# A change to a kernel

A Trainium2 kernel in raw Bass. Each change is traced through the code before it is run; then its result is given, and at the end why.

## The inputs

From the reference program:

~~~python
kernel_name = 'mk_xattn_ffn_d4_seqx_r8_d6fe4b'
~~~

The reference program's inputs, by name, type and shape:

~~~text
x: float32 [16, 56, 128]
ctx_1024: float32 [16, 1500, 128]
mask_BxS2_bk0: bool [16, 1500]
L0_xattn_Wq: float32 [128, 128]
L0_ffn_Wg: float32 [128, 8]
L0_ffn_bg: float32 [8]
L0_ffn_W1: float32 [8, 128, 512]
L0_ffn_b1: float32 [8, 512]
L0_ffn_W2: float32 [8, 512, 128]
L0_ffn_b2: float32 [8, 128]
L1_xattn_Wq1: float32 [128, 128]
L1_xattn_Wk1: float32 [128, 128]
L1_xattn_Wv1: float32 [128, 128]
L1_xattn_Wq2: float32 [128, 128]
L1_xattn_Wk2: float32 [128, 128]
L1_xattn_Wv2: float32 [128, 128]
L1_xattn_fc1_w: float32 [128, 128]
L1_xattn_fc1_b: float32 [128]
L1_xattn_fc2_w: float32 [128, 128]
L1_xattn_fc2_b: float32 [128]
L1_xattn_ln1_g: float32 [128]
L1_xattn_ln1_b: float32 [128]
L1_xattn_ln2_g: float32 [128]
L1_xattn_ln2_b: float32 [128]
L1_xattn_ln3_g: float32 [128]
L1_xattn_ln3_b: float32 [128]
L1_ffn_w_gate: float32 [384, 128]
L1_ffn_w_up: float32 [384, 128]
L1_ffn_w_down: float32 [128, 384]
L2_xattn_Wq: float32 [128, 1024]
L2_xattn_bq: float32 [1024]
L2_xattn_Wv: float32 [128, 1024]
L2_xattn_bv: float32 [1024]
L2_xattn_Wfc: float32 [1152, 128]
L2_xattn_bfc: float32 [128]
L2_xattn_gamma: float32 [128]
L2_xattn_beta: float32 [128]
L2_ffn_Win: float32 [128, 64]
L2_ffn_bin_: float32 [64]
L2_ffn_W1: float32 [64, 16]
L2_ffn_b1: float32 [64, 16]
L2_ffn_W2: float32 [64, 16]
L2_ffn_b2: float32 [64]
L2_ffn_Wout: float32 [64, 128]
L2_ffn_bout: float32 [128]
L3_xattn_W_Q: float32 [128, 128]
L3_xattn_b_Q: float32 [128]
L3_xattn_W_K: float32 [128, 128]
L3_xattn_b_K: float32 [128]
L3_xattn_W_V: float32 [128, 128]
L3_xattn_b_V: float32 [128]
L3_xattn_W_O: float32 [128, 128]
L3_xattn_b_O: float32 [128]
L3_ffn_router_w: float32 [128, 8]
L3_ffn_w1: float32 [8, 128, 512]
L3_ffn_b1: float32 [8, 512]
L3_ffn_w2: float32 [8, 512, 128]
L3_ffn_b2: float32 [8, 128]
L3_ffn_gamma: float32 [8, 128]
L3_ffn_beta: float32 [8, 128]
~~~

## The kernel

This version passes the check below. Parts that the changes do not touch are left out, as marked.

~~~python
from contextlib import ExitStack
import numpy as np
import concourse.bass as bass
from concourse import mybir
F32 = mybir.dt.float32
F32R = mybir.dt.float32r
I32 = mybir.dt.int32
U8 = mybir.dt.uint8
ALU = mybir.AluOpType
ACT = mybir.ActivationFunctionType
X_AXIS = mybir.AxisListType.X
XY_AXES = mybir.AxisListType.XY
BATCH, TOK, D = 16, 56, 128
PAIRS = BATCH // 2
HALF = 64
# ... lines 16 to 21 stand in the diff
ROWS = HEADS * TOK
TILES = BATCH * ROWS // 128
BATCH_TILES = ROWS // 128
EXPERTS, FF = 8, 512
FCHUNKS = FF // 128
FFN1 = 384
# ... lines 28 to 34 left out
SET_ROWS = HEADS // SETS * TOK
VCOLS = 17
# ... lines 37 to 55 left out
def run_steps(eng, total, lag, unroll, step, peeled=0):
    first = -(-lag // unroll) * unroll
    loops = (total - first) // unroll - peeled
    for n in range(first):
        step(n, n % unroll, n)
    if loops > 0:
        with eng.Fori(first // unroll, first // unroll + loops) as i:
            for u in range(unroll):
                step(i * unroll + u, u, None)
    for n in range(first + max(loops, 0) * unroll, total + lag):
        step(n, n % unroll, n)
def live(known, lag, total):
    return known is None or lag <= known < total + lag
class Stack:
# ... lines 70 to 72 left out
    def sem(self, ctx, name):
        sem = ctx.enter_context(self.nc.semaphore(f"{self.stage}_{name}"))
# ... lines 75 to 90 left out
    def sb(self, ctx, name, shape, dt=F32):
        return ctx.enter_context(self.nc.sbuf_tensor(f"{self.stage}_{name}", shape, dt))
def rsqrt(v, chain, out, var, eps, w):
    ve, half, y2, tt = w[0], w[1], w[2], w[3]
    v.tensor_scalar(half, var, eps, -0.5, ALU.add, ALU.mult)
# ... lines 96 to 98 left out
    for _ in range(3):
        chain(v.tensor_tensor(y2, out, out, ALU.mult))
        chain(v.tensor_tensor(tt, y2, half, ALU.mult))
        chain(v.scalar_tensor_tensor(out=out, in0=tt, scalar=1.5, in1=out, op0=ALU.add, op1=ALU.mult))
def layer_norm(v, chain, dst, src, w, eps, ready=None):
    stats, mv, rstd, work = w
    for t in range(PAIRS):
        last = v.bn_stats(stats[:, t, :], src[:, t, :])
    chain(last)
    for t in range(PAIRS):
        last = v.bn_aggr(mv[:, t, :], stats[:, t, :])
    chain(last)
    rsqrt(v, chain, rstd[:, :], mv[:, :, 1], eps, [work[:, k, :] for k in range(4)])
    for t in range(PAIRS):
        last = v.tensor_scalar(dst[:, t, :], src[:, t, :], mv[:, t, 0:1], rstd[:, t:t + 1],
                               ALU.subtract, ALU.mult)
        if ready is not None and t % (PAIRS // 2) == PAIRS // 2 - 1:
            last.then_inc(ready, 1)
    if ready is None:
        chain(last)
    else:
        v.wait_ge(ready, 2)
class Kernel(Stack):
# ... lines 122 to 172 left out
    def local_attention(self, stage, self_keys, load_ahead=None):
        nc, t = self.nc, self.t
        self.stage = stage
        X, XN, ident, blockm, PS = self.X, self.XN, self.ident, self.blockm, self.PS
        scale = 1.0 / np.sqrt(8.0) if self_keys else 1.0 / np.sqrt(float(D))
        with ExitStack() as ctx:
            XT = self.sb(ctx, "XT", [128, PAIRS, 128])
# ... lines 180 to 182 left out
            S = self.sb(ctx, "S", [128, PAIRS, 128])
# ... lines 184 to 192 left out
            (w_in, c_in, c_zero, fold_ps, fold_in, xn_ready, xt_ps, xt_in, qt_ps, qt_in, e_ps, s_ready,
             p_ready, p_done, pt_ps, pt_in, o_ps, o_in, z_ps, step, cnt_in, len_ps) = (
                self.sem(ctx, n) for n in (
                    "w_in", "c_in", "c_zero", "fold_ps", "fold_in", "xn_ready", "xt_ps", "xt_in",
# ... lines 197 to 201 left out
            def _(sp):
# ... lines 203 to 209 left out
                else:
# ... lines 211 to 215 left out
                    for par in range(2):
                        sp.dma_start(C[HALF * par:HALF * par + TOK, :, :], cv[par, 0:TOK]).then_inc(c_in, 16)
                        sp.dma_start(KT[:, :, par, 0:TOK], tv[par, :, :, 0:TOK]).then_inc(c_in, 16)
            @block.tensor
            def _(pe):
# ... lines 221 to 233 left out
                if not self_keys:
                    pe.wait_ge(c_in, 64)
                for k in range(2):
                    pe.wait_ge(qt_in, k + 1)
                    for j in range(4):
                        keys = (XT[:, 4 * k + j, :] if self_keys
# ... lines 240 to 252 left out
                for k in range(2):
# ... lines 254 to 257 left out
                    mm.then_inc(o_ps, 1)
# ... lines 259 to 265 left out
            def _(act):
# ... lines 267 to 279 left out
                for k in range(2):
                    act.wait_ge(o_ps, k + 1)
                    act.copy(flat(OT)[:, 512 * k:512 * k + 512], PS[:, 2 + k, :]).then_inc(o_in, 1)
            @block.vector
            def _(v):
# ... lines 285 to 291 left out
                if self_keys:
# ... lines 293 to 295 left out
                    v.tensor_reduce(red[:, 3, :], S[:, :, :], X_AXIS, ALU.add).then_inc(cnt_in, 1)
# ... lines 297 to 312 left out
                v.tensor_tensor(S[:, :, :], S[:, :, :], red[:, 0, :].unsqueeze(2).to_broadcast([128, PAIRS, 128]),
                                ALU.subtract).then_inc(s_ready, 1)
# ... lines 315 to 332 left out
    def moe(self, stage, final):
        nc, t = self.nc, self.t
        self.stage = stage
        X, XN, ident, PS = self.X, self.XN, self.ident, self.PS
        W1, W2 = (t["L3_ffn_w1"], t["L3_ffn_w2"]) if final else (t["L0_ffn_W1"], t["L0_ffn_W2"])
        B1 = t["b1T3"] if final else t["b1T0"]
        with ExitStack() as ctx:
            XT = self.sb(ctx, "XT", [128, PAIRS, 128])
# ... lines 341 to 355 left out
            if final:
# ... lines 357 to 359 left out
                R = self.sb(ctx, "R", [128, PAIRS, D])
# ... lines 361 to 377 left out
            def _(sp):
# ... lines 379 to 388 left out
                def load(i):
                    for s in range(2):
                        wait_for(sp, w_used[s], i)
                        sp.dma_start(w1[s][:, :], W1[bass.ds(2 * i + s, 1)].rearrange("a d f -> d (a f)")
                                     ).then_inc(w_slot[s], 16)
                        sp.dma_start(w2[s][:, :, :], W2[bass.ds(2 * i + s, 1)].rearrange(
                            "a (c f) d -> f (a c) d", f=128)).then_inc(w_slot[s], 16)
                expert_pairs(sp, load)
            @block.tensor
            def _(pe):
# ... lines 399 to 422 left out
                def experts(i):
                    for s in range(2):
# ... lines 425 to 429 left out
                        for half in range(2):
                            for c in range(FCHUNKS):
                                wait_for(pe, h_in[c], 4 * i + (2 * s + half))
# ... lines 433 to 443 left out
                        for half in range(2):
                            for c in range(FCHUNKS):
                                pe.wait_ge(h_in[c], 4 * i + 2 * s + half + 1)
                            for j in range(4):
                                p = 4 * half + j
                                for c in range(FCHUNKS):
                                    mm = pe.matmul(PS[:, 4 + 2 * s + half, 128 * j:128 * j + 128],
# ... lines 451 to 459 left out
            def _(act):
# ... lines 461 to 469 left out
                def experts(i):
                    for s in range(2):
                        for half in range(2):
                            if half == 0:
                                wait_for(act, w_used[1 - s], i + s)
                            for c in range(FCHUNKS):
                                act.wait_ge(h_ps, 16 * i + 8 * s + 4 * half + c + 1)
                                settle(act, self.passed)
                                act.activation(
                                    HT[:, c, 4 * half:4 * half + 4, :, 0:TOK].rearrange("p t a q -> p (t a) q"),
                                    PS[:, c, 0:HALF_TOK].rearrange("p (t q) -> p t q", q=TOK), ACT.Gelu,
                                    bias=b1[:, bass.ds(2 * i + s, 1), c]).then_inc(h_in[c], 1)
# ... lines 482 to 488 left out
            def _(g):
                g.memset(HT[:, :, :, :, TOK:HALF], 0.0).then_inc(h_zero, 1)
                def split_w1(i, s):
# ... lines 492 to 496 left out
                    g.tensor_tensor(w1l[s][:, :], w1[s][:, :], w1h[s][:, :], ALU.subtract
                                    ).then_inc(w1_split[s], 1)
                if final:
                    def pair(i):
                        for s in range(2):
# ... lines 502 to 506 left out
                            g.tensor_tensor(XB[s][:, :, :], XN[:, :, :],
                                            b2[:, bass.ds(2 * i + s, 1), :].to_broadcast([128, PAIRS, D]),
# ... lines 509 to 516 left out
            def _(v):
                chain = Chain(v, step)
                layer_norm(v, chain, XN, X, ln, 1e-5, xn_ready)
                for k in range(2):
                    v.wait_ge(xth_in, k + 1)
                    v.tensor_tensor(flat(XTl)[:, 512 * k:512 * k + 512], PS[:, k, :],
                                    flat(XTh)[:, 512 * k:512 * k + 512], ALU.subtract).then_inc(xtl_in, 1)
# ... lines 524 to 532 left out
                def experts(i):
                    for s in range(2):
# ... lines 535 to 547 left out
                        if final:
# ... lines 549 to 552 left out
                            for p in range(PAIRS):
                                last = v.bn_stats(stats[:, p, :], R[:, p, :])
                            chain(last)
                            settle(v, self.passed)
                            for p in range(PAIRS):
                                last = v.bn_aggr(mv[:, p, :], stats[:, p, :])
                            chain(last)
                            rsqrt(v, chain, rstd[:, :], mv[:, :, 1], 1e-6, [work[:, k, :] for k in range(4)])
                            chain(v.tensor_tensor(gscale[:, :], rstd[:, :],
                                                  G[:, :, bass.ds(2 * i + s, 1)].rearrange("p t a -> p (t a)"),
                                                  ALU.mult))
                            for p in range(PAIRS):
                                last = v.tensor_scalar(R[:, p, :], R[:, p, :], mv[:, p, 0:1],
                                                       gscale[:, p:p + 1], ALU.subtract, ALU.mult)
                            chain(last)
                            chain(v.tensor_tensor(
                                R[:, :, :], R[:, :, :],
                                gamma[:, bass.ds(2 * i + s, 1), :].to_broadcast([128, PAIRS, D]), ALU.mult))
                            chain(v.tensor_tensor(X[:, :, :], X[:, :, :], R[:, :, :], ALU.add))
                        else:
                            for p in range(PAIRS):
                                last = v.scalar_tensor_tensor(
                                    out=X[:, p, :], in0=Y[:, p, :], scalar=G[:, p, bass.ds(2 * i + s, 1)],
                                    in1=X[:, p, :], op0=ALU.mult, op1=ALU.add)
                            chain(last)
# ... lines 578 to 580 left out
    def gates(self, v, chain, logits, lg, red, G, l_ready, p_ready, final, bias):
        shape = [128, PAIRS, EXPERTS]
        wide = lambda r: r.unsqueeze(2).to_broadcast(shape)
# ... lines 584 to 586 left out
        else:
            chain(v.tensor_tensor(L, logits, bias[:, :].unsqueeze(1).to_broadcast(shape), ALU.add))
        chain(v.tensor_reduce(red[:, 0, :], L, X_AXIS, ALU.max))
        v.tensor_tensor(less, L, wide(red[:, 0, :]), ALU.subtract).then_inc(l_ready, 1)
        for k, (src, hit) in enumerate(((L, best), (L2, cand))):
            if k:
                chain(v.tensor_reduce(red[:, 0, :], src, X_AXIS, ALU.max))
            chain(v.tensor_tensor(cand, src, wide(red[:, 0, :]), ALU.is_equal))
            chain(v.tensor_tensor(cand, cand, self.e_idx[:, :, :], ALU.mult))
            chain(v.tensor_reduce(red[:, 1 + k, :], cand, X_AXIS, ALU.min))
# ... lines 597 to 604 left out
        chain(v.tensor_reduce(red[:, 3, :], G[:, :, :] if final else P, X_AXIS, ALU.add))
        chain(v.reciprocal(red[:, 4, :], red[:, 3, :]))
        chain(v.tensor_tensor(G[:, :, :], G[:, :, :], wide(red[:, 4, :]), ALU.mult))
    def layer_one(self):
        t = self.t
        self.stage = "l1"
        with ExitStack() as whole:
# ... lines 612 to 614 left out
            c = [self.sb(ctx, f"c{s}", [CHUNK, 2 * CHUNKS, D]) for s in range(2)]
# ... lines 616 to 618 left out
            gb = self.sb(ctx, "gb", [128, 2, 2, D])
            W = self.sb(ctx, "W", [128, 3 * FFN1])
            cT_in = [self.sem(ctx, f"cT_in{s}") for s in range(2)]
            c_in = [self.sem(ctx, f"c_in{s}") for s in range(2)]
            w_in, ffn_in = self.sem(ctx, "w_in"), self.sem(ctx, "ffn_in")
            def load_features(sp, n, u):
# ... lines 625 to 632 stand in the diff
                    sp.dma_start(w[:, k, :], src).then_inc(w_in, 16)
                sp.dma_start(col[:, :], t["L1_xattn_fc1_b"].unsqueeze(1)).then_inc(w_in, 16)
                sp.dma_start(row[:, :], t["L1_xattn_fc2_b"].unsqueeze(0)).then_inc(w_in, 16)
                for k, src in enumerate(("ln2_g", "ln2_b", "ln3_g", "ln3_b")):
                    sp.dma_start(gb[:, k // 2, k % 2, :], t["L1_xattn_" + src].partition_broadcast(128)
                                 ).then_inc(w_in, 16)
                for n in range(2):
                    load_features(sp, n, n)
                    load_keys(sp, n, n)
# ... lines 642 to 647 left out
            self.cross_attention(w, col, row, gb, cT, c, w_in, cT_in, c_in, load_features, load_keys,
# ... lines 649 to 651 left out
    def cross_attention(self, w, col, row, gb, cT, c, w_in, cT_in, c_in, load_features, load_keys,
# ... lines 653 to 655 left out
        X, XN, ident, PS = self.X, self.XN, self.ident, self.PS
        scale = 1.0 / float(np.sqrt(8.0))
        with ExitStack() as ctx:
            XT = self.sb(ctx, "XT", [128, PAIRS, 128])
# ... lines 660 to 664 left out
            PT = [self.sb(ctx, f"PT{s}", [CHUNK, CHUNKS * 128]) for s in range(2)]
# ... lines 666 to 670 left out
            (fold_ps, fold_in, xt_ps, xt_in, qt_ps, qt_in, q_in, e_ps, cnt_in, len_ps, len_in,
             pad_in, top_in, p_in, pt_ps, pt_in, o_ps, o_in, step, ot_ps, ot_in, z_ps,
             n2_ready, h_ps, h_in, y_ps) = (self.sem(ctx, n) for n in (
                 "fold_ps", "fold_in", "xt_ps", "xt_in", "qt_ps", "qt_in", "q_in", "e_ps", "cnt_in",
                 "len_ps", "len_in", "pad_in", "top_in", "p_in", "pt_ps", "pt_in", "o_ps",
                 "o_in", "step", "ot_ps", "ot_in", "z_ps", "n2_ready", "h_ps", "h_in", "y_ps"))
            inv_in, kidx_in = self.sem(ctx, "inv_in"), self.sem(ctx, "kidx_in")
            block = ctx.enter_context(nc.Block())
            flat = lambda a: a[:, :, :].rearrange("p t m -> p (t m)")
# ... lines 680 to 691 stand in the diff
                       allow_small_or_imprecise_dtypes=True).then_inc(kidx_in, 1)
                g.wait_ge(qt_in, 2)
                def one(n, u, known):
                    if live(known, 0, PAIRS):
                        if known is None or known >= 2:
                            g.wait_ge(e_ps, n - 1)
                        g.tensor_copy(q[u][:, :], QT[:, bass.ds(n, 1), :].rearrange("p a m -> p (a m)")
                                      ).then_inc(q_in, 1)
                run_steps(g, PAIRS, 1, 2, one)
            @block.tensor
            def _(pe):
# ... lines 703 to 714 left out
                def one(n, u, known):
# ... lines 716 to 727 left out
                    if live(known, 1, PAIRS):
                        pe.wait_ge(p_in, n)
                        for b in range(BANKS):
                            for j in range(4):
                                at = CHUNK * (4 * b + j)
                                mm = pe.transpose(PS[0:CHUNK, 3 * (1 - u) + b, 128 * j:128 * j + 128],
                                                  P[1 - u][:, at:at + CHUNK], ident[:, :])
                            mm.then_inc(pt_ps, 1)
                    if live(known, 0, PAIRS):
                        pe.wait_ge(cnt_in, n + 1)
                        if known is None or known >= 2:
                            pe.wait_ge(o_in, n - 1)
                        pe.matmul(PS[:, 6 + u, 256:257], self.pick[:, :], small[:, COUNT, u:u + 1],
# ... lines 741 to 747 stand in the diff
                                               PT[1 - u][:, 128 * k + HALF * par:128 * k + HALF * par + HALF],
                                               c[1 - u][:, CHUNKS * par + k, :],
                                               start=(k == 0), stop=(k == CHUNKS - 1))
                        mm.then_inc(o_ps, 1)
                run_steps(pe, PAIRS, 1, 2, one)
                pe.wait_ge(o_in, PAIRS)
# ... lines 754 to 781 left out
            def _(act):
# ... lines 783 to 790 left out
                def one(n, u, known):
                    if live(known, 1, PAIRS):
                        if known is None or known >= 3:
                            act.wait_ge(o_ps, n - 2)
                        for b in range(BANKS):
                            act.wait_ge(pt_ps, 3 * n - 2 + b)
                            act.copy(PT[1 - u][:, 512 * b:512 * b + 512], PS[0:CHUNK, 3 * (1 - u) + b, :]
# ... lines 798 to 804 left out
                run_steps(act, PAIRS, 1, 2, one)
# ... lines 806 to 816 left out
            def _(v):
# ... lines 818 to 822 left out
                def one(n, u, known):
# ... lines 824 to 846 left out
                    if live(known, 1, PAIRS):
                        v.wait_ge(o_ps, n)
                        v.reciprocal(small[:, INV, 1 - u:2 - u], small[:, SUM, 1 - u:2 - u]).then_inc(inv_in, 1)
                        v.wait_ge(inv_in, n)
                        v.tensor_scalar(ON[:, bass.ds(n - 1, 1), :].rearrange("p a d -> p (a d)"),
                                        PS[:, 7 - u, 0:D], small[:, INV, 1 - u:2 - u], None,
                                        ALU.mult).then_inc(o_in, 1)
                run_steps(v, PAIRS, 1, 2, one)
# ... lines 855 to 868 left out
    def dequantised_weights(self, v, chain, W, WQ, wmax):
        wb = W[:, :].rearrange("p (n k) -> p n k", k=QBLOCK)
        wq = WQ[:, :].rearrange("p (n k) -> p n k", k=QBLOCK)
        wide = lambda r: r.unsqueeze(2).to_broadcast([128, 3 * FFN1 // QBLOCK, QBLOCK])
        chain(v.tensor_reduce(wmax[:, 0, :], wb, X_AXIS, ALU.max, apply_absolute_value=True))
# ... lines 874 to 878 left out
    def quantised_ffn(self, WQ):
        nc, t = self.nc, self.t
        self.stage = "l1q"
        X, XN, ident, PS = self.X, self.XN, self.ident, self.PS
        with ExitStack() as ctx:
            XT = self.sb(ctx, "XT", [128, PAIRS * 128])
# ... lines 885 to 953 left out
            def _(v):
                chain = Chain(v, step)
                tops = [0]
                def scale_of(a):
                    n = tops[0] = tops[0] + 1
                    v.tensor_reduce(red[:, 0:1], a, X_AXIS, ALU.max, apply_absolute_value=True).then_inc(top_in, 1)
                    v.wait_ge(top_ps, n)
                    v.tensor_reduce(top1[0:1, 0:1], PS[0:1, 7, 0:128], X_AXIS, ALU.max).then_inc(top1_in, 1)
# ... lines 962 to 994 left out
    def unit_ffn(self):
        nc, t = self.nc, self.t
        self.stage = "l2f"
        X, XN, ident, PS = self.X, self.XN, self.ident, self.PS
        JJ = INNER // 2
        with ExitStack() as ctx:
            XT = self.sb(ctx, "XT", [128, PAIRS * 128])
# ... lines 1002 to 1009 left out
            WO = self.sb(ctx, "WO", [128, JJ, D])
            S = self.sb(ctx, "S", [128, PAIRS * 128])
# ... lines 1012 to 1014 left out
            (w_in, c_ps, c_in, xn_ready, xt_ps, xt_in, s_ps, s_in, h_in, wo_in, z_ps, step) = (
                self.sem(ctx, n) for n in ("w_in", "c_ps", "c_in", "xn_ready", "xt_ps", "xt_in", "s_ps",
# ... lines 1017 to 1020 left out
            def _(sp):
                for par in range(2):
                    rows = slice(M2 * par, M2 * par + M2)
                    sp.dma_start(win[:, par, :], t["L2_ffn_Win"]).then_inc(w_in, 16)
                    sp.dma_start(bin_[rows, :], t["L2_ffn_bin_"].unsqueeze(1)).then_inc(w_in, 16)
                    sp.dma_start(wout[rows, :], t["L2_ffn_Wout"]).then_inc(w_in, 16)
                    for k, name in enumerate(("W1", "b1", "W2")):
                        sp.dma_start(cols[rows, k, :], t[f"L2_ffn_{name}_halves"][par]).then_inc(w_in, 16)
                sp.dma_start(b2[:, :], t["L2_ffn_b2"].unsqueeze(1)).then_inc(w_in, 16)
                sp.dma_start(bout[:, :], t["L2_ffn_bout"].unsqueeze(1)).then_inc(w_in, 16)
# ... lines 1031 to 1058 left out
            def _(act):
# ... lines 1060 to 1071 left out
                act.wait_ge(c_in, 1)
# ... lines 1073 to 1077 left out
            def _(v):
# ... lines 1079 to 1081 left out
                for j in range(JJ):
                    last = v.tensor_scalar(WO[:, j, :], wout[:, :], cols[:, 2, j:j + 1], None, ALU.mult)
                last.then_inc(wo_in, 1)
                v.wait_ge(c_ps, 1)
                v.tensor_tensor(ccol[:, :], PS[:, 7, 0:1], bout[:, :], ALU.add).then_inc(c_in, 1)
# ... lines 1087 to 1089 left out
    def head_attention(self, stage, J, weights, padded):
# ... lines 1091 to 1093 left out
        with ExitStack() as whole:
# ... lines 1095 to 1104 left out
            def load_context(sp, b):
                one = bass.ds(b, 1)
                sp.dma_start(cT[:, :], t["ctxT"][one].rearrange("a d k -> d (a k)")).then_inc(raw_in, 16)
                sp.dma_start(c[:, :].rearrange("k (c d) -> k c d", d=D), t["ctx_1024"][one].rearrange(
                    "a (c k) d -> k (a c) d", k=CHUNK)).then_inc(raw_in, 16)
            early = whole.enter_context(ExitStack())
            XT = self.sb(early, "XT", [128, PAIRS, 128])
# ... lines 1112 to 1118 left out
    def fold_heads(self, stage, J, scale, QP, CH, cout, wx, XT, heads, tokens, weights,
# ... lines 1120 to 1122 left out
        X, XN, ident, PS = self.X, self.XN, self.ident, self.PS
        query_out = weights.get("query_out")
        with ExitStack() as ctx:
# ... lines 1126 to 1135 left out
            (w_in, b_ps, b_in, wide_in, c_in, xn_ready, xt_ps, xt_in, q_ps, q_in, step, ql_ps) = (
                self.sem(ctx, n) for n in ("w_in", "b_ps", "b_in", "wide_in", "c_in", "xn_ready", "xt_ps",
# ... lines 1138 to 1143 left out
            def _(sp):
# ... lines 1145 to 1149 left out
                sp.dma_start(bo[:, :], weights["bo"].unsqueeze(1)).then_inc(wide_in, 16)
# ... lines 1151 to 1187 left out
            def _(act):
# ... lines 1189 to 1198 left out
                act.wait_ge(c_in, 1)
# ... lines 1200 to 1205 left out
            def _(v):
# ... lines 1207 to 1216 left out
                v.sem_inc(c_in, 1)
                for g in range(4):
                    v.wait_ge(b_in, g + 1)
                    v.tensor_tensor(BHl[:, 512 * g:512 * g + 512], PS[:, g, :],
                                    BHh[:, 512 * g:512 * g + 512], ALU.subtract).then_inc(bl_in, 1)
                for k in range(2):
                    v.wait_ge(xt_in, k + 1)
                    v.tensor_tensor(flat(XTl)[:, 512 * k:512 * k + 512], PS[:, 2 + k, :],
                                    flat(XTh)[:, 512 * k:512 * k + 512], ALU.subtract).then_inc(xtl_in, 1)
# ... lines 1226 to 1230 left out
    def attend(self, stage, QP, QH, QL, padded, cT, c, raw_in, load_context):
        nc, t = self.nc, self.t
        self.stage = stage + "att"
        ident, PS = self.ident, self.PS
        with ExitStack() as ctx:
# ... lines 1236 to 1245 left out
            (high_in, split, split_step, q_in, e_ps, top_in, p_in, pn_in, pt_ps, hi_in, lo_in,
             o_ps, pair_in, single_in, inv_in, mask_in) = (self.sem(ctx, n) for n in (
# ... lines 1248 to 1270 left out
            def _(sp):
                def load(b, u, known):
                    if not live(known, 0, BATCH):
                        return
                    if known is None or known >= 1:
                        sp.wait_ge(split, 4 * b)
                        load_context(sp, b)
                    if padded:
                        if known is None or known >= 2:
                            sp.wait_ge(mask_in, b - 1)
                            settle(sp, self.passed)
                        sp.dma_start(mask8[u][:, :], t["mask"][bass.ds(b, 1)].to_broadcast([128, KEYS])
                                     ).then_inc(mask_raw[u], 16)
                run_steps(sp, BATCH, 2, 2, load)
            @block.gpsimd
            def _(g):
                chain = Chain(g, split_step)
                def low_part(slot, k):
                    half = slice(k % 2 * (KEYS // 2), (k % 2 + 1) * (KEYS // 2))
# ... lines 1290 to 1297 left out
                def split_query(n, m):
# ... lines 1299 to 1303 left out
                    g.tensor_tensor(QL[m % 2][:, :], QP[:, at], QH[m % 2][:, :], ALU.subtract).then_inc(q_in, 1)
# ... lines 1305 to 1321 left out
            def _(pe):
                def one(n, u, known):
                    s, s1 = u % 2, (u + 1) % 2
                    if live(known, 0, TILES):
# ... lines 1326 to 1328 left out
                        for g in range(BANKS):
                            if known is None or known >= 2:
                                pe.wait_ge(lo_in, 3 * n - 5 + g)
                            keys = slice(BANK_KEYS * g, BANK_KEYS * g + BANK_KEYS)
# ... lines 1333 to 1346 left out
                    if live(known, back, TILES):
# ... lines 1348 to 1360 left out
                        for k in chunks:
                            first, last = k == 0, k == CHUNKS - 1
# ... lines 1363 to 1379 left out
                        if chunks[-1] == CHUNKS - 1:
                            mm.then_inc(o_ps, size)
                run_steps(pe, TILES, LAG, UNROLL, one)
            @block.scalar
            def _(act):
# ... lines 1385 to 1392 left out
                def one(n, u, known):
                    s, s1 = u % 2, (u + 1) % 2
                    if live(known, 1, TILES):
                        u1 = (u - 1) % UNROLL
                        if known is None or known - 1 - place_free(u1) >= 0:
                            act.wait_ge(o_ps, n - place_free(u1))
                        for g in range(BANKS):
                            act.wait_ge(pt_ps, 3 * n - 2 + g)
                            act.copy(PT[:, 4 * g:4 * g + 4, PLACE[u1], 0, :],
                                     PS[0:CHUNK, 3 * s1 + g, :].rearrange("k (c r) -> k c r", r=128)
# ... lines 1403 to 1412 left out
                    if size == 2 and chunks[0] > 0 and live(known, back, TILES):
                        a = (u - back) % UNROLL
                        act.wait_ge(o_ps, n - back + 2)
                        if PLACE[a] < PLACE[a + 1]:
                            act.copy(QP[:, bass.ds((n - back) * 128, 256)], PS[:, bank(a), 0:256]
                                     ).then_inc(pair_in, 2)
                        else:
                            for j in range(2):
                                act.copy(QP[:, bass.ds((n - back + j) * 128, 128)],
# ... lines 1422 to 1426 left out
                    if u % BT in (1, 3) and (known is None or known < TILES - BT):
                        b = n // BT
                        act.wait_ge(raw_in, 32 * b + 64)
                        if known is None or known >= BT:
                            act.wait_ge(e_ps if u % BT == 1 else o_ps, BT * b)
# ... lines 1432 to 1438 left out
                run_steps(act, TILES, LAG, UNROLL, one, peeled=1)
            @block.vector
            def _(v):
                def one(n, u, known):
# ... lines 1443 to 1461 left out
                    if live(known, 1, TILES):
                        at = PLACE[(u - 1) % UNROLL]
                        for g in range(BANKS):
                            v.wait_ge(hi_in, 3 * n - 2 + g)
                            v.tensor_tensor(PT[:, 4 * g:4 * g + 4, at, 1, :],
                                            PS[0:CHUNK, 3 * s1 + g, :].rearrange("k (c r) -> k c r", r=128),
                                            PT[:, 4 * g:4 * g + 4, at, 0, :], ALU.subtract
# ... lines 1469 to 1476 left out
                    if size == 1 and live(known, back, TILES):
                        v.wait_ge(o_ps, n - back + 1)
# ... lines 1479 to 1481 left out
                        v.tensor_tensor(QP[:, bass.ds((n - back) * 128, 128)],
# ... lines 1483 to 1485 left out
                v.tensor_tensor(cTl[:, 0, :], cT[:, :], cTh[:, 0, :], ALU.subtract).then_inc(split, 2)
                v.wait_ge(high_in, 2)
                v.tensor_tensor(cc[:, 0, :, 1, :], c[:, :].rearrange("k (c d) -> k c d", d=D),
                                cc[:, 0, :, 0, :], ALU.subtract).then_inc(split, 2)
                run_steps(v, TILES, LAG, UNROLL, one)
# ... lines 1491 to 1493 left out
        X, XN, ident, PS = self.X, self.XN, self.ident, self.PS
# ... lines 1495 to 1557 left out
    def attend_sets(self, OC, cout, WOS, wos_in):
        nc, t = self.nc, self.t
        self.stage = "l3att"
        X, XN, ident, PS = self.X, self.XN, self.ident, self.PS
# ... lines 1562 to 1564 left out
        HROWS = SET_ROWS // 2
        ROWS17 = SETS * VCOLS
        with ExitStack() as ctx:
# ... lines 1568 to 1570 left out
            QB = [self.sb(ctx, f"QB{s}", [99, SETS, SET_ROWS], F32R) for s in range(2)]
            KS = [self.sb(ctx, f"KS{s}", [99, SETS, KEYS], F32R) for s in range(2)]
            VS = [self.sb(ctx, f"VS{s}", [CHUNK, CHUNKS, SETS, SETS * VCOLS], F32R) for s in range(2)]
            cT = [self.sb(ctx, f"cT{s}", [128, KEYS]) for s in range(2)]
            SEL = self.sb(ctx, "SEL", [ROWS17, SETS, VCOLS])
            inv = self.sb(ctx, "inv", [ROWS17, SETS, TOK])
# ... lines 1577 to 1583 stand in the diff
            XT = self.sb(early, "XT", [128, PAIRS, 128])
            WQ3 = self.sb(early, "WQ3", [128, SETS, 3, 32])
            bq3 = self.sb(early, "bq3", [96, SETS])
            wo, bv, bo = (self.sb(early, n, [128, m]) for n, m in (("wo", 128), ("bv", 1), ("bo", 1)))
            t2 = [self.sb(early, f"t2_{s}", [96, HALF_TOK]) for s in range(2)]
            mask8 = self.sb(early, "mask8", [BATCH, KEYS], U8)
# ... lines 1590 to 1595 left out
            P = [self.sb(ctx, f"P{s}", [CHUNK, CHUNKS, SET_ROWS]) for s in range(2)]
            PH, PL = ([self.sb(ctx, f"{n}{s}", [CHUNK, HALVED, SET_ROWS], F32R) for s in range(2)]
# ... lines 1598 to 1603 left out
            (k_ps, kh_in, kl_in, v_ps, vh_in, vl_in, wos_clear, den_ps, inv_in, on_in, qb_in, sr_ps, top_in, nh_in, negs_in, t_ps, m_in,
             st_ps, p_in, ph_in, pl_in, o_ps, o_in) = (self.sem(ctx, n) for n in (
                 "k_ps", "kh_in", "kl_in", "v_ps", "vh_in", "vl_in", "wos_clear", "den_ps", "inv_in", "on_in", "qb_in", "sr_ps", "top_in", "nh_in",
                 "negs_in", "t_ps", "m_in", "st_ps", "p_in", "ph_in", "pl_in", "o_ps", "o_in"))
# ... lines 1608 to 1617 left out
            def _(sp):
# ... lines 1619 to 1621 left out
                sp.dma_start(bk[:, :], t["L3_xattn_b_K"].unsqueeze(1)).then_inc(w_in, 16)
                sp.dma_start(wv[:, :], t["L3_xattn_W_V"]).then_inc(w_in, 16)
                for r in range(3):
                    sp.dma_start(WQ3[:, :, r, :], t["L3_xattn_W_Q"].rearrange("i (g r) -> i g r", r=32)
                                 ).then_inc(q_w_in, 16)
                    for g in range(SETS):
                        sp.dma_start(bq3[32 * r:32 * r + 32, g:g + 1],
                                     t["L3_xattn_b_Q"][32 * g:32 * g + 32].unsqueeze(1)).then_inc(q_w_in, 16)
                sp.dma_start(wo[:, :], t["L3_xattn_W_O"]).then_inc(q_w_in, 16)
                sp.dma_start(bv[:, :], t["L3_xattn_b_V"].unsqueeze(1)).then_inc(q_w_in, 16)
                sp.dma_start(bo[:, :], t["L3_xattn_b_O"].unsqueeze(1)).then_inc(q_w_in, 16)
                one_row = lambda p, m: self.ones[0:p, 0:CHUNK].unsqueeze(1).to_broadcast([p, m, CHUNK])
                for s in range(2):
                    sp.dma_start(KS[s][97:99, :, :].bitcast(F32).rearrange("p g (c k) -> p (g c) k", k=CHUNK),
                                 one_row(2, SETS * CHUNKS)).then_inc(ones_in, 16)
                    sp.dma_start(QB[s][96:97, :, :].bitcast(F32).rearrange("p g (c k) -> p (g c) k", k=HROWS),
                                 one_row(1, 2 * SETS)[:, :, 0:HROWS]).then_inc(ones_in, 16)
                sp.dma_start(cT[1][:, :], t["ctxT"][1]).then_inc(ct_in[1], 16)
                def remap(b):
# ... lines 1641 to 1645 left out
                    sp.dma_start(KS[s][96:97, :, :].bitcast(F32),
                                 maskb[b:b + 1, :].bitcast(F32).unsqueeze(1).to_broadcast([1, SETS, KEYS])
# ... lines 1648 to 1653 left out
                def extract(b):
                    sp.wait_ge(o_in, SETS * (b + 1))
                    for h in range(SETS):
                        rows = slice(VCOLS * h, VCOLS * h + VCOLS)
                        sp.dma_start(OC[rows, b, :, :], OB[rows, :, TOK * h:TOK * h + TOK]
# ... lines 1659 to 1681 left out
            def project_values(pe, s, i, bank):
                for j in range(4):
                    at = CHUNK * (4 * i + j)
                    mm = pe.matmul(PS[0:CHUNK, bank, 128 * j:128 * j + 128], cT[s][:, at:at + CHUNK], wv[:, :],
# ... lines 1686 to 1688 left out
            def _(pe):
# ... lines 1690 to 1711 left out
                def one(n, u, known):
                    b = n // SETS
                    def rows(half):
                        s, g = u // SETS, u % SETS
                        if half == 0:
                            pe.wait_ge(ks_in[s][g], n // UNROLL * 48 + 48)
                        if half == 0 and g == 0:
# ... lines 1719 to 1721 left out
                        if half == 0:
                            pe.wait_ge(qb_in, n + 1)
                        if known is None or known + half > 0:
                            pe.wait_ge(top_in, 2 * n + half)
                        for i in range(BANKS):
                            if i == 2 and half == 0:
# ... lines 1728 to 1731 left out
                            mm = pe.matmul(PS[0:HROWS, i, 0:BANK_KEYS],
                                           QB[s][0:97, g, HROWS * half:HROWS * half + HROWS],
# ... lines 1734 to 1736 left out
                    def turned(part):
# ... lines 1738 to 1743 left out
                        for k in range(PART):
# ... lines 1745 to 1747 left out
                            at = CHUNK * (PART * part + k)
                            mm = pe.matmul(PS[0:CHUNK, 3 + k // 2, SET_ROWS * (k % 2):SET_ROWS * (k % 2) + SET_ROWS],
                                           KS[s][:, g, at:at + CHUNK], QB[s][:, g, :], start=True, stop=True)
                        mm.then_inc(st_ps, 1)
                    def maxima():
                        if known is None or known >= 3:
                            pe.wait_ge(o_in, n - 2)
                        pe.wait_ge(negs_in, n)
                        for half in range(2):
                            mm = pe.transpose(PS[0:3, 6 + (u - 1) % 2, 256 + HROWS * half:256 + HROWS * half + HROWS],
                                              negs[:, (u - 1) % 2, half, :].bitcast(F32), ident[0:HROWS, 0:HROWS])
                        mm.then_inc(t_ps, 1)
                    def values(chunks):
# ... lines 1761 to 1771 left out
                        for k in chunks:
                            first, last = k == 0, k == CHUNKS - 2
# ... lines 1774 to 1781 left out
                        if last:
                            mm.then_inc(o_ps, 1)
# ... lines 1784 to 1830 left out
            def _(act):
# ... lines 1832 to 1846 left out
                def one(n, u, known):
                    b = n // SETS
                    s = (u - 1) % 2
                    def powers(part):
                        act.wait_ge(st_ps, 2 * n - 1 + part)
                        if part == 0 and (known is None or known >= 3):
                            act.wait_ge(o_ps, n - 2)
                        act.activation(
                            P[s][:, PART * part:PART * part + PART, :].rearrange("p (i j) r -> p i (j r)", j=2),
                            PS[0:CHUNK, 3:6, 0:2 * SET_ROWS], ACT.Exp).then_inc(p_in, 1)
                    def high_part(part):
                        some = slice(PART * part, min(PART * part + PART, HALVED))
                        act.wait_ge(p_in, 2 * n - 1 + part)
                        act.copy(PH[s][:, some, :], P[s][:, some, :]).then_inc(ph_in, 1)
                    def outputs():
                        a = (u - 2) % UNROLL
                        act.wait_ge(o_ps, n - 1)
# ... lines 1864 to 1884 left out
                run_steps(act, GROUPS, LAG, UNROLL, one, peeled=1)
            @block.gpsimd
            def _(g):
# ... lines 1888 to 1892 left out
                chain(g.memset(negs[:, :, :, :].bitcast(F32), 1.0))
                chain(g.memset(SEL[:, :, :], 0.0))
                chain(g.memset(BM[:, :], 1.0))
                for r in range(3):
                    rows = BM[32 * r:32 * r + 32, :]
                    chain(g.affine_select(out=rows, in_=rows, compare_op=ALU.is_ge, fill=0.0, base=0,
                                          pattern=[[-8, SETS]], channel_multiplier=1))
                    chain(g.affine_select(out=rows, in_=rows, compare_op=ALU.is_ge, fill=0.0, base=7,
# ... lines 1901 to 1904 left out
                def low_queries(n):
                    g.wait_ge(qh_in, n + 1)
                    g.tensor_tensor(queries(n)[32:64], wide(t2[n % 2][32:64, :]), queries(n)[32:64], ALU.subtract
                                    ).then_inc(q3_in, 1)
                def block_queries(b, s, x):
                    g.tensor_tensor(
                        QB[s][0:96, x, :].rearrange("p (h q) -> p h q", q=TOK),
                        Q3[0:96, x, bass.ds(b, 1), :].to_broadcast([96, SETS, TOK]),
                        BM[:, :].unsqueeze(2).to_broadcast([96, SETS, TOK]), ALU.mult).then_inc(qb_in, 1)
# ... lines 1914 to 1920 left out
                def one(n, u, known):
# ... lines 1922 to 1926 left out
                    if live(known, 1, GROUPS):
                        s = (u - 1) % 2
                        for part in range(2):
                            g.wait_ge(ph_in, 2 * n - 1 + part)
                            some = slice(PART * part, min(PART * part + PART, HALVED))
                            g.tensor_tensor(PL[s][:, some, :], P[s][:, some, :], PH[s][:, some, :],
                                            ALU.subtract).then_inc(pl_in, 1)
                run_steps(g, GROUPS, LAG, UNROLL, one, peeled=1)
            @block.vector
            def _(v):
                chain = Chain(v, step)
                def low_keys(b, i, bank):
                    at = slice(BANK_KEYS * i, BANK_KEYS * i + BANK_KEYS)
                    v.wait_ge(kh_in, b * BANKS + i + 1)
                    v.scalar_tensor_tensor(out=kl[:, at], in0=PS[:, bank, 0:BANK_KEYS], scalar=bk[:, 0:1],
                                           in1=kh[:, at], op0=ALU.add, op1=ALU.subtract).then_inc(kl_in, 1)
                def low_values(b, s, i, bank):
                    v.wait_ge(vh_in, b * BANKS + i + 1)
                    v.tensor_tensor(heads(s, i)[:, :, 8:16], PS[0:CHUNK, bank, :].rearrange("p (x j) -> p x j", j=8),
                                    heads(s, i)[:, :, 0:8], ALU.subtract).then_inc(vl_in, 1)
                layer_norm(v, chain, XN, X, ln, 1e-5, xn_ready)
                v.wait_ge(maskf_in, 1)
                chain(v.tensor_reduce(some[:, 0:1], maskf[:, :], X_AXIS, ALU.min))
# ... lines 1950 to 1959 left out
                def scaled(n):
# ... lines 1961 to 1963 left out
                    v.scalar_tensor_tensor(
                        out=wide(t2[n % 2][:, :]), in0=wide(PS[0:96, 6 + n % 2, 0:HALF_TOK]),
                        scalar=bq3[:, n // 2:n // 2 + 1],
                        in1=fcol[0:96, 8 * (n % 2):8 * (n % 2) + 8].unsqueeze(2).to_broadcast([96, 8, TOK]),
# ... lines 1968 to 1974 left out
                def one(n, u, known):
# ... lines 1976 to 1994 left out
                    if live(known, 0, GROUPS):
                        v.wait_ge(sr_ps, 2 * n + 1)
                        v.tensor_reduce(negm[:, u % 2, 0:1], PS[0:HROWS, 0:3, 0:BANK_KEYS], XY_AXES,
                                        ALU.max, negate=True).then_inc(top_in, 1)
                    if g == 0 and live(known, 8, GROUPS):
                        v.wait_ge(inv_in, (n - SETS) // SETS)
                        settle(v, self.passed)
                        on = OC[:, bass.ds((n - UNROLL) // SETS, 1), :, :].rearrange("p b g q -> p (b g) q")
                        v.tensor_tensor(on, on, inv[:, :, :], ALU.mult).then_inc(on_in, 1)
                    if live(known, 0, GROUPS):
                        v.wait_ge(sr_ps, 2 * n + 2)
                        v.tensor_reduce(negm[:, u % 2, 1:2], PS[0:HROWS, 0:3, 0:BANK_KEYS], XY_AXES,
                                        ALU.max, negate=True).then_inc(top_in, 1)
                        v.wait_ge(top_in, 2 * n + 2)
                        if known is None or known >= 2:
                            v.wait_ge(t_ps, n - 1)
                        v.tensor_copy(negs[:, u % 2, :, 1], negm[:, u % 2, :]).then_inc(nh_in, 1)
                        v.wait_ge(nh_in, n + 1)
                        v.tensor_tensor(negs[:, u % 2, :, 2], negm[:, u % 2, :], negs[:, u % 2, :, 1],
                                        ALU.subtract).then_inc(negs_in, 1)
                run_steps(v, GROUPS, LAG, UNROLL, one, peeled=1)
                v.wait_ge(on_in, BATCH + 1)
    def join_sets(self, OC, cout, WOS):
        nc = self.nc
        self.stage = "l3comb"
        X, ident, PS = self.X, self.ident, self.PS
        with ExitStack() as ctx:
            ZT = self.sb(ctx, "ZT", [128, BATCH, HALF])
            zeroed, zt_ps, zt_in, z_ps, step = (
# ... lines 2024 to 2080 left out
        k.PS = ctx.enter_context(nc.psum_tensor("PS", [128, 8, 512], F32))
# ... lines 2082 to 2097 left out
def arrange(inputs):
# ... lines 2099 to 2102 left out
    a["ctxT"] = turned("ctx_1024", (0, 2, 1))
# ... lines 2104 to 2128 left out
~~~

## The check

Each version is built for the chip and then run in the instruction-level simulator with its race detector on. The run must end, and the outputs must be finite and agree with the reference within bounds. A version can fail by a data race, a semaphore race, a deadlock, NaN or inf, wrong values, a read of memory that it has not written, or a refusal by the build. The simulator fills memory that was never written with NaN and refuses most reads of bytes that still belong to an earlier tile. The race detector takes semaphore waits and drains, with what follows from them, as order. Queue order serves between TensorE's matmuls and transposes, except in the row-tile case below; on another engine it does not order a compute instruction's write after an earlier compute instruction's read, whatever the distance. It also counts as data races, when nothing orders them, two engines on one PSUM bank and 32-partition quadrant, reads included; two matmuls from different row tiles of one tiling mode into one bank and quadrant; and two Pool instructions in which different Q7 cores both read or both write the same 16 partitions, the cores being counted from each operand's start partition. A wait on an engine's compute instruction covers its earlier compute instructions. Most reads of SBUF or PSUM bytes last written under another tensor's name are refused, padding included.

## Change 1, to the kernel above

~~~diff
--- before.py
+++ after.py
@@ -16,6 +16,7 @@
 KEYS = 1500
 CHUNK = 125
 CHUNKS = KEYS // CHUNK
+EVEN = CHUNK // 16 * 16
 BANKS = 3
 BANK_KEYS = KEYS // BANKS
 HEADS = 16
@@ -625,8 +626,9 @@
                 sp.dma_start(cT[u][:, :, :], t["ctxT"][bass.ds(2 * n, 2)].rearrange("a d k -> d a k")
                              ).then_inc(cT_in[u], 16)
             def load_keys(sp, n, u):
-                sp.dma_start(c[u][:, :, :], t["ctx_1024"][bass.ds(2 * n, 2)].rearrange(
-                    "a (c k) d -> k (a c) d", k=CHUNK)).then_inc(c_in[u], 16)
+                keys = t["ctx_1024"][bass.ds(2 * n, 2)].rearrange("a (c k) d -> k (a c) d", k=CHUNK)
+                for rows in (slice(0, EVEN), slice(EVEN, CHUNK)):
+                    sp.dma_start(c[u][rows, :, :], keys[rows]).then_inc(c_in[u], 16)
             def load_ahead(sp):
                 for k, src in enumerate((t["Wq2T"], t["Wk2T"], t["L1_xattn_Wv2"], t["L1_xattn_fc1_w"],
                                          t["L1_xattn_fc2_w"])):
@@ -680,12 +682,13 @@
             @block.sync
             def _(sp):
                 def load(n, u, known):
-                    if known is None or known >= 2:
+                    if known is None or 2 <= known < PAIRS:
                         sp.wait_ge(e_ps, n - 1)
                         load_features(sp, n, u)
-                        sp.wait_ge(o_ps, n - 1)
-                        load_keys(sp, n, u)
-                run_steps(sp, PAIRS, 2, 2, lambda n, u, known: load(n, u, known) if live(known, 0, PAIRS) else None)
+                    if known is None or 3 <= known < PAIRS + 1:
+                        sp.wait_ge(o_ps, n - 2)
+                        load_keys(sp, n - 1, 1 - u)
+                run_steps(sp, PAIRS, 4, 2, load)
             @block.gpsimd
             def _(g):
                 g.iota(kidx[:, :], [[1, KEYS]], base=0, channel_multiplier=0,
@@ -741,7 +744,7 @@
                                   start=True, stop=True).then_inc(len_ps, 1)
                     if live(known, 1, PAIRS):
                         pe.wait_ge(pt_in, 3 * n)
-                        pe.wait_ge(c_in[1 - u], 8 * (n - 1 - (1 - u)) + 16)
+                        pe.wait_ge(c_in[1 - u], 16 * (n - 1 - (1 - u)) + 32)
                         for par in range(2):
                             for k in range(CHUNKS):
                                 mm = pe.matmul(PS[HALF * par:HALF * par + HALF, 7 - u, 0:D],
@@ -1577,7 +1580,7 @@
             kh, kl = (self.sb(ctx, n, [128, KEYS], F32R) for n in ("kh", "kl"))
             OB = self.sb(ctx, "OB", [SETS * VCOLS, SETS, SET_ROWS])
             BM = self.sb(ctx, "BM", [96, SETS])
-            negm = self.sb(ctx, "negm", [HROWS, 2, 2])
+            negm = PS[0:HROWS, 6:8, 500:502]
             negs = self.sb(ctx, "negs", [HROWS, 2, 2, 3], F32R)
             wk, wv, bk = (self.sb(ctx, n, [128, m]) for n, m in (("wk", 128), ("wv", 128), ("bk", 1)))
             early = ctx.enter_context(ExitStack())
~~~

### Trace

1. The diff, in order.
- Constants: `EVEN = CHUNK // 16 * 16` = 112.
- `load_keys`: one DMA into `c[u]` becomes two, rows 0:112 and 112:125. Each adds 16 to `c_in[u]`.
- `load` in the `cross_attention` sync block: the lag goes from 2 to 4. Keys now trail features by one step, as `load_keys(sp, n - 1, 1 - u)` after `o_ps >= n - 2`. The guards are now explicit.
- The PE wait on `c_in[1 - u]`: `8 * (...) + 16` becomes `16 * (...) + 32`.
- `attend_sets`: `negm` leaves SBUF and becomes `PS[0:HROWS, 6:8, 500:502]`, which is PSUM banks 6 and 7, columns 500 and 501.

2. Does the split cover `c[u]`? Rows 0:112 and 112:125 are disjoint and make up 125. In the source, `(a c)` merges because 12 chunks of 125 rows are the 1500 keys of one batch, so slicing `keys[rows]` on k leaves the other dims alone. The SBUF partition stays in dim 0. The 13-row part uses fewer engines, but its increment still totals 16, as the Trainium skill's DMA page states. The split is sound.

3. Does the new count match? For pair m = n-1, the slot is 1-u and m-(1-u) = 2t for trip t. The wait is 32t + 32.
- m=0: 32. m=1: 32. m=2: 64. m=7: 2t = 6, so 128.
- Each trip adds 32 to its slot, so only both full DMAs satisfy the wait.
- Could a later trip's increments fill in? The refill of slot m%2 by pair m+2 is issued after `o_ps >= m+1`. That increment comes from the matmuls behind the `c_in` wait, so the older DMAs have already landed. No mixing occurs.

4. The `load` schedule, with `run_steps(sp, 8, 4, 2, load)`: first = 4, loops = (8-4)//2 = 2, and the tail is n = 8..11.
- known 0, 1: nothing.
- known 2: features 2 after `e_ps >= 1`.
- known 3: features 3 after `e_ps >= 2`, then keys 2 into slot 0 after `o_ps >= 1`.
- Loop n=4 (u=0): features 4, then keys 3 into slot 1 after `o_ps >= 2`.
- Loop n=7 (u=1): features 7, then keys 6 into slot 0 after `o_ps >= 5`.
- known 8 (u=0): `3 <= 8 < 9`, so keys 7 into slot 1 after `o_ps >= 6`. known 9..11: nothing.
Pairs 2..7 are each loaded once, and pair n-1 waits for pair n-3, the previous user of its slot.

5. Can the new order on the sync queue deadlock? Keys n-1 sit behind features n, which need `e_ps >= n-1`, the energies of pair n-2. PE consumes keys n-1 in its step n, while energies of pair n-2 belong to step n-2. Keys n-1 also need `o_ps >= n-2`, pair n-3, which again belongs to PE step n-2. Both waits look back, so no cycle forms. The layer-one part closes.

6. Now `negm`. `ROWS = HEADS * TOK` and `SET_ROWS = HEADS // SETS * TOK`. `L3_xattn_W_Q` is cut into sets of 32 over 128 features, so SETS = 4, SET_ROWS = 224 and HROWS = 112. The view spans partitions 0..111, all four quadrants, of banks 6 and 7. Slot `u % 2` selects the bank: group n has its negm in bank 6 + n%2.

7. Are the operands legal? The writer is `v.tensor_reduce(negm[:, u % 2, 0:1], PS[0:HROWS, 0:3, ...])`, a VectorE fp32 write to PSUM, which is allowed. The readers are `v.tensor_copy(negs..., negm...)` and a `tensor_tensor` with negm in PSUM and `negs` in SBUF. That is one PSUM tensor input, within the rule. Both columns are written before they are read (`top_in >= 2n + 2`). No printed GpSimd line reads negm. The build has no visible ground for refusal.

8. Who else uses banks 6 and 7 in the loop? `maxima` writes `PS[0:3, 6 + (u - 1) % 2, 256 + ...]`, quadrant 0, for group n-1. In step n its target is the other bank from negm of group n. The same bank is touched by vector step n+1, which first waits `sr_ps >= 2(n+1)+1`. The matmuls raising it follow step n's `maxima` on the TensorE queue, if step n's pieces all come before step n+1's, as `one` implies. The transposes are therefore ordered before that write.

9. What about the attention outputs? `maxima` for group n-1 waits `o_in >= n - 2`, meaning the output of group n-3 has been evacuated. Group n-3 has the parity of n-1, so that wait protects a bank shared by the `values` output and the transposed maxima: columns from 256 for the maxima, 0..223 for the 68-row output. The output of group m then lives in bank 6 + m%2. The lines of `values` that name the bank and the body of `outputs` are left out; this placement is inferred from the wait and from banks 0..2 and 3..5 being taken by `sr` and `st`.

10. A middle trip, n = 10. Vector writes `negm[:, 0, 0:1]`, bank 6, after `sr_ps >= 21`. It writes column 1 after `sr_ps >= 22`, then reads bank 6 twice. Around this time PE works on the values of group 8, also bank 6: ACT's `outputs` in step n has `a = (u - 2) % UNROLL` and waits `o_ps >= n - 1` = 9, so group n-2 = 8 finishes in this step. After the half-0 rows of group 10, PE has `turned` and `values` pieces to run. Its wait toward the vector reduce before the next rows, `top_in >= 2 * n + half`, holds back nothing in between. PE can be writing bank 6, quadrants 0..2, while vector writes or reads it.

11. Does any wait separate ACT's evacuation? ACT reads group 8 from bank 6 after `o_ps >= 9` and raises `o_in` to 9. Vector in step 10 waits only on `sr_ps`, `top_in`, `t_ps >= 9` and `nh_in`. `t_ps >= 9` is the transpose of group 8, issued in step 9, and step 9's `maxima` needs `o_in >= 7`. So vector knows of group 6's evacuation, not group 8's. PE first needs `o_in >= 9` in step 11's `maxima`. The ACT read and vector's column-1 write and reads of `negm` in bank 6, quadrants 0..2, are unordered. The Trainium skill's PSUM page names this pairing as a collision even on disjoint columns.

12. Could values be lost instead? The output uses columns below 224 and the maxima stop at 256 + 224 = 480, so columns 500 and 501 survive those. `project_values` fills all 512 columns of its bank, but its bank argument inside the loop is not printed. The conflict of steps 10 and 11 stands without it.

13. Weighing. The layer-one edits hold: counts, slots and waits agree. The moved negm puts VectorE traffic in banks where TensorE writes outputs and ScalarE drains them, with the old waits protecting only an SBUF buffer. The first failure expected is a bank conflict in `attend_sets`. The remaining doubt is the unseen output bank.

Verdict before the run: it fails with a data race (chance of passing: 4 in 100).

### Result

The version failed with a data race.

~~~text
PsumBankConflict: PSUM bank conflict (core 0): DVE WRITE(PS) and the earlier PE WRITE(PS) both use PSUM bank 6, partitions 0-31, and nothing orders them: the earlier instruction is PE instruction #5789 and engine DVE is only synchronized with PE instructions through #5778.
Prior Instruction I-7250 :  PE Matmult out=[dt.float32@PS_set+3072:[[4096, 68], [1, 224]]] in=[dt.float32@l3att_P0_set+2464:[[2688, 125], [1, 224]], dt.float32@l3att_VS0_set+2992:[[3264, 125], [1, 68]]] start_tensor_calc=False stop_tensor_calc=False tile_size=(128, 128) tile_position=(0, 0) 
Current Instruction I-10084 : DVE TensorReduce wait:S[l3att_sr_ps]>=5 out=[dt.float32@PS_set+3572:[[4096, 112], [1, 1]]] in=[dt.float32@PS_set:[[4096, 112], [512, 3], [1, 500]]] op=AluOpType.max axis=AxisListType.XY negate=True  update:S[l3att_top_in]++1
~~~

## Trying a fix

Step 10 found it, with n = 2: `sr_ps` >= 5, DVE writes PS+3572 (bank 6, column 500) against PE #5789's values matmul at PS+3072; DVE knows PE through #5778. Only `negm = PS[...]` causes this. `negm` must leave PSUM; its old SBUF tensor has sufficient waits.

~~~diff
--- before.py
+++ after.py
@@ -1581,5 +1581,5 @@
             OB = self.sb(ctx, "OB", [SETS * VCOLS, SETS, SET_ROWS])
             BM = self.sb(ctx, "BM", [96, SETS])
-            negm = PS[0:HROWS, 6:8, 500:502]
+            negm = self.sb(ctx, "negm", [HROWS, 2, 2])
             negs = self.sb(ctx, "negs", [HROWS, 2, 2, 3], F32R)
             wk, wv, bk = (self.sb(ctx, n, [128, m]) for n, m in (("wk", 128), ("wv", 128), ("bk", 1)))
~~~

With `negm` in SBUF, VectorE no longer writes or reads banks 6 and 7 for it, which removes both the TensorE and the ScalarE conflict. The space and the waits are those of the passing version. The run got past layer one before stopping, so the split key loads and later refills raised no race there. What remains is a wrong value seen only at the final comparison, which the counts and slots of steps 2 to 5 speak against. Chance of passing: 96 in 100.

The patched version passed the check.

The pass confirms that taking `negm` out of PSUM cures the fault, with no wait added. It gives up the PSUM placement of `negm`; the split key loads and the later refills stay. "PE #5789's values matmul" rests partly on left-out lines of `values`; the operands `l3att_P0` and `l3att_VS0` make it very likely. The patched version was not run on a chip.

## Why change 1 failed

The check's rule decides the case: two engines on one PSUM bank and 32-partition quadrant need an order between them, whatever the columns. It agrees with the Trainium skill's PSUM page. Before the change `negm` was a tensor of its own in SBUF, so its waits only had to order its own writes and reads.

A chip would be harmed when the two overlap in time: the PSUM page measures `PSUM_COLLISION`, mostly dropped VectorE writes and status 1004.

The trace in hindsight. Step 10 decided it and holds: the message shows its pair at n = 2 instead of 10. Step 11's list of VectorE waits covers only the printed lines: lines 1976 to 1994 of `one` are left out, and `low_keys` and `low_values` wait on `kh_in` and `vh_in`. Step 9 inferred the output bank; the matmul's output of 68 partitions by 224 columns, starting at the first column of bank 6, bears it out. Step 10 also rested on the unseen order of the PE pieces. Unless a left-out wait orders it, the ScalarE read in step 11 would be a second conflict, which the message does not show; the patched version has no `negm` in PSUM, so it can have neither. It keeps the layer-one edits of steps 2 to 5, and the check accepted them.

To carry over. When a small buffer moves from SBUF into spare columns of a PSUM bank, check every engine that uses that bank and quadrant against the waits around each access. Waits that protected the SBUF buffer need not order the bank's other users, and free columns give no protection.
